# Token pruning, multi-head attention and top-2 mixture-of-experts on audio tokens

A Trainium2 kernel in raw Bass, and a series of changes to it. Each change is traced through the code, then its result is given.

The kernel handles the batch in groups of four items: it scores and ranks tokens, keeps 87 per item, and gathers them as three tiles of 116 rows. Each group then passes through normalisation, a 12-head attention, a second normalisation, and a shared expert plus three routed ones. Each engine runs its own `step`, which overlaps the attention of group g with the expert work of the group before and the preparation of the groups after. Matrix results go through the eight PSUM banks, and buffers such as `xn`, `xs`, `lst` and `lmv` are reused by both normalisations. Only semaphore waits order the engines; `wait` turns a group number into a cumulative count, so each group must contribute a fixed number of increments.

## The inputs

The reference program's inputs, by name, type and shape:

~~~text
x: float32 [128, 125, 192]
L0_tok_gamma: float32 [192]
L0_tok_beta: float32 [192]
L0_tok_w: float32 [192]
L0_tok_b: float32 [1]
L0_attn_w_qkv: float32 [192, 2304]
L0_attn_w_out: float32 [768, 192]
L0_attn_b_out: float32 [192]
L0_ffn_shared_gate: float32 [192, 384]
L0_ffn_shared_up: float32 [192, 384]
L0_ffn_shared_down: float32 [384, 192]
L0_ffn_routed_gate: float32 [3, 192, 384]
L0_ffn_routed_up: float32 [3, 192, 384]
L0_ffn_routed_down: float32 [3, 384, 192]
L0_ffn_router_w: float32 [192, 3]
L0_ffn_routing_bias: float32 [3]
~~~

## The kernel

This version passes the check below. Parts that the changes do not touch are left out, as marked.

~~~python
from contextlib import ExitStack
import concourse.bass as bass
from concourse import mybir
ALU = mybir.AluOpType
ACT = mybir.ActivationFunctionType
F32 = mybir.dt.float32
F32R = mybir.dt.float32r
F16 = mybir.dt.float16
I16 = mybir.dt.int16
U32 = mybir.dt.uint32
AX_X = mybir.AxisListType.X
LN_EPS = 1e-5
HEADS = 12
DH = 64
TOPK = 2
class Group:
    def __init__(self, reg, off=0):
        self.reg, self.off = reg, off
    def __add__(self, n):
        return Group(self.reg, self.off + n)
    def count(self, per, k):
        fixed = self.off * per + k
        return fixed if self.reg is None else self.reg * per + fixed
    def index(self):
        return self.count(1, 0)
def wait(eng, sem, g, per, k):
    v = g.count(per, k)
    if not isinstance(v, int) or v > 0:
        eng.wait_ge(sem, v)
def wait_apart(eng, sem, g, per, k, passed):
    wait(eng, sem, g, per, k)
    eng.sem_inc(passed, 1)
def audio_tower_kernel(nc, x, gamma, beta, tok_w, tok_b, w_qkv, w_out, b_out, sh_gate, sh_up, sh_down,
                       rt_gate, rt_up, rt_down, router_w, routing_bias, out):
    B, N, D = x.shape
    KEEP = int(N * 0.7)
    GB = 4
    NG = B // GB
    TOK = GB * KEEP
    NT = 3
    TT = TOK // NT
    D1 = 128
    D2 = D - D1
    INNER = HEADS * DH
    E = rt_gate.shape[0]
    NE = E + 1
    I = sh_gate.shape[1]
    IC = I // 128
    HC = NE * IC
    QK = 2 * INNER // 128
    OC = INNER // 128
    HU = GB
    UNITS = HEADS
    PH = HEADS // 2
    VH = INNER // 2
    NV = 2 * NT
    NPR = NV + QK
    WC = 3 * INNER + NE * 2 * I
    PIECE = 768
    NPQ = 3 * INNER // PIECE
    NPW = WC // PIECE
    PIECES = [2, 0, 1] + list(range(NPQ, NPW))
    SCALE = DH ** -0.5
    assert TOK % NT == 0 and TOK <= 512 and NE * IC == UNITS and 2 * I == PIECE and E == 3 and TOPK == 2
    PAIRS = [(b, t) for b in range(GB) for t in range(NT)
             if b * KEEP < (t + 1) * TT and (b + 1) * KEEP > t * TT]
    NP = len(PAIRS)
    with ExitStack() as ctx:
        def sb(name, shape, dt=F32):
            return ctx.enter_context(nc.sbuf_tensor(name, shape, dt))
        def sem(name):
            return ctx.enter_context(nc.semaphore(name))
# ... lines 73 to 134 left out
        ps = ctx.enter_context(nc.psum_tensor("ps", [128, 8, 512], F32))
        GU0 = 4
        names = """ld_const ld_bias ld_w0 ld_w1 ld_x st_out ld_small
            c_ident c_mask c_ones c_neg c_gw c_bw c_s0 c_rw w_his w_los_d w_los_p
            f_bn f_aggr f_negmu f_eps f_rstd f_xc f_dot f_scale f_score f_bc f_rank f_rk f_mask
            f_sel f_row f_idx ld_h ld_v hbs
            x_bn x_aggr x_eps x_rstd x_norm x_hi x_lo
            y_bn y_aggr y_eps y_rstd y_norm y_hi y_lo
            xt_pe xev_a xev_d prj prj_a prj_d
            s_pe snmx sexp srec pnm t_pe pte pv_pe oev_a oev_d wo_pe h2s
            yt_pe yev_a yev_d gate_pe up_pe tanhs silus hts dn_pe comb
            passed_d passed_p passed_s
            rdot rz rexp rone rprob rcmp rkeep rden_s cws""".split()
        S = {n: sem("s_" + n) for n in names}
        def bank(k, parts, cols):
            return ps[0:parts, k, 0:cols]
        def qk_chunk(n):
            c, k = divmod(n - NV, 2)
            return OC * k + c
        DVE_OUT = [n for n in range(NPR) if n % 4 == 3]
        ACT_OUT = [n for n in range(NPR) if n % 4 != 3]
        assert all(n < NV or qk_chunk(n) >= OC for n in DVE_OUT)
        def copied(eng, g, n):
            d, a = sum(m <= n for m in DVE_OUT), sum(m <= n for m in ACT_OUT)
            wait(eng, S["prj_a"], g, len(ACT_OUT), a)
            wait(eng, S["prj_d"], g, len(DVE_OUT), d)
        TERMS = [("lo", 0, 0), ("hi", 0, 2), ("lo", 1, 1), ("hi", 1, 1), ("hi", 0, 0)]
        half = {"hi": w_hi, "lo": w_lo}
        CS = 4 * NT
        def tile_and_pair(n):
            return [(0, 0), (1, 0), (0, 1), (1, 1), (2, 0), (2, 1)][n]
        block = ctx.enter_context(nc.Block())
        @block.sync
        def _(sp):
            def bcast(dst, src, done):
                sp.dma_start(dst, src.partition_broadcast(128)).then_inc(S[done], 16)
            def load_x(g):
                v = g.index()
                src = x[v * GB:v * GB + GB] if isinstance(v, int) else x[bass.ds(v * GB, GB), :, :]
                sp.dma_start(xt[:, :, :], src.rearrange("b n d -> n b d")).then_inc(S["ld_x"], 16)
            def load_piece(k):
                if k >= 2:
                    if k - 2 < NPQ:
                        sp.wait_ge(S["w_los_d"], k - 1)
                    else:
                        sp.wait_ge(S["w_los_p"], k - 1 - NPQ)
                if k < NPQ:
                    c = PIECES[k]
# ... lines 183 to 191 left out
            def store(g):
                wait_apart(sp, S["comb"], g, CS, CS, S["passed_s"])
                v = g.index()
                flat = out.rearrange("b k d -> (b k) d")
                dst = flat[v * TOK:(v + 1) * TOK] if isinstance(v, int) else flat[bass.ds(v * TOK, TOK), :]
                sp.dma_start(dst.rearrange("(t q) d -> q t d", t=NT), acc[:, :, :]).then_inc(S["st_out"], 16)
# ... lines 198 to 228 left out
            def step(g, ffn, nxt, nxt2):
                if nxt2:
                    wait_apart(sp, S["f_dot"], g + 1, GB, GB, S["passed_s"])
                    load_x(g + 2)
                if ffn:
                    store(g + -1)
                if nxt:
                    align_v(g + 1)
# ... lines 237 to 245 left out
        def _(pe):
# ... lines 247 to 262 left out
            def to_features(banks, done):
                for k in range(3):
                    for t in range(NT):
                        last = mm(ps[:, banks[k], t * TT:(t + 1) * TT], xs[:, t, 128 * k:128 * (k + 1)].bitcast(F32),
                                  ident[0:TT, 0:TT], start=True, stop=True, is_transpose=True)
                    last.then_inc(done, 1)
            def tokens_to_features(g):
                wait(pe, S["x_hi"], g, 1, 1)
                wait(pe, S["x_lo"], g, 1, 1)
                wait(pe, S["sexp"], g, HU * UNITS, 0)
                wait(pe, S["pte"], g, UNITS, 0)
                to_features((0, 1, 2), S["xt_pe"])
# ... lines 275 to 312 left out
            def scores(g, k):
# ... lines 314 to 319 left out
                for b in range(GB):
                    for odd in range(2):
                        rows, cols = slice(DH * odd, DH * (odd + 1)), slice(KEEP * b, KEEP * (b + 1))
                        last = mm(ps[0:KEEP, odd, cols], qk[rows, k, cols], qk[rows, OC + k, cols], start=True, stop=True)
                last.then_inc(S["s_pe"], 1)
            def transpose_p(g, u):
                wait(pe, S["pnm"], g, UNITS, u + 1)
                if u > 0:
                    wait(pe, S["pte"], g, UNITS, u)
                for b in range(GB):
                    last = mm(ps[0:KEEP, 2, b * KEEP:(b + 1) * KEEP], p[:, u % 4, b, :], ident[0:KEEP, 0:KEEP],
                              start=True, stop=True, is_transpose=True)
                last.then_inc(S["t_pe"], 1)
            def weigh_v(g, k, ranked=False):
                wait(pe, S["pte"], g, UNITS, 2 * k + 2)
                if k == 0:
                    wait(pe, S["ld_v"], g, 16 * NP, 16 * NP)
                if k == 0 and ranked:
                    wait(pe, S["f_idx"], g + 1, 1, 1)
                if k > 0:
                    wait(pe, S["oev_a" if k % 2 else "oev_d"], g, OC // 2, (k + 1) // 2)
                for b in range(GB):
                    for odd in range(2):
                        u = 2 * k + odd
                        last = mm(ps[DH * odd:DH * (odd + 1), 3, b * KEEP:(b + 1) * KEEP], v1[:, b, DH * u:DH * (u + 1)],
                                  pT[:, odd, b, :], start=True, stop=True)
                last.then_inc(S["pv_pe"], 1)
            def gate_up(g, c, projected):
                if c == 0:
                    wait(pe, S["yev_a"], g, 2, 2)
                    wait(pe, S["yev_d"], g, 1, 1)
                    if g.reg is None and g.off == 0:
                        pe.wait_ge(S["w_his"], NPW)
                        pe.wait_ge(S["w_los_p"], NPW - NPQ)
                if c == 0 and not projected:
                    wait(pe, S["comb"], g, CS, 0)
                if c >= 2:
                    wait(pe, S["hts"], g, HC, c - 1)
                e, ic = divmod(c, IC)
                for up in range(2):
                    if c < 2 and projected:
                        m = NPR - 1 - (NPR - 1 - 2 * c - up) % 4
                        copied(pe, g + 1, m)
                    dst = bank(GU0 + 2 * (c % 2) + up, 128, TOK)
                    c0 = 3 * INNER + e * 2 * I + up * I + 128 * ic
                    for k, (hl, wc, xk) in enumerate(TERMS):
                        last = mm(dst, half[hl][:, wc, c0:c0 + 128], yT[:, xk, :], start=(k == 0), stop=(k == 4))
                    last.then_inc(S["up_pe" if up else "gate_pe"], 1)
            def down(g, n):
                t, pair = tile_and_pair(n)
                if n == 0:
                    wait(pe, S["hts"], g, HC, HC - 1)
# ... lines 372 to 377 left out
                for e in range(2):
                    for c in range(IC):
                        ex = 2 * pair + e
                        last = mm(ps[0:TT, GU0 + n % 4, D * e:D * (e + 1)], hT[:, ex * IC + c, TT * t:TT * (t + 1)],
                                  w_down[:, ex, c, :], start=(c == 0), stop=(c == IC - 1))
                last.then_inc(S["dn_pe"], 1)
            def project_out(g, nxt):
                wait(pe, S["oev_a"], g, OC // 2, OC // 2)
                wait(pe, S["oev_d"], g, OC // 2, OC // 2)
                if nxt:
                    wait(pe, S["xev_a"], g + 1, 2, 1)
                else:
                    wait(pe, S["sexp"], g, HU * UNITS, HU * UNITS)
                if g.reg is None and g.off == 0:
                    pe.wait_ge(S["ld_small"], 16 * (1 + NE))
# ... lines 393 to 398 left out
            def experts_to_features(g):
                wait(pe, S["y_hi"], g, 1, 1)
                wait(pe, S["y_lo"], g, 1, 1)
                wait(pe, S["h2s"], g, 2, 2)
                to_features((0, 2, 1), S["yt_pe"])
            def step(g, ffn, nxt, nxt2, attn=True):
                for k in range(PH + 1):
                    if attn and 0 < k < PH:
                        scores(g, k)
                    if nxt and k == 0:
                        select(g + 1)
                    if attn and k >= 1:
                        transpose_p(g, 2 * k - 2)
                    if ffn:
                        gate_up(g + -1, 2 * k, attn) if k < PH else down(g + -1, 0)
                    if attn and k >= 1:
                        transpose_p(g, 2 * k - 1)
                    if ffn:
                        gate_up(g + -1, 2 * k + 1, attn) if k < PH else down(g + -1, 1)
                    if attn and k >= 1:
                        weigh_v(g, k - 1, nxt)
                if nxt:
                    tokens_to_features(g + 1)
                if ffn:
                    for n in range(2, 2 * NT):
                        down(g + -1, n)
                if attn:
                    project_out(g, nxt)
                if nxt:
                    project(g + 1, g + 2 if nxt2 else None, g)
                elif attn:
                    experts_to_features(g)
# ... lines 431 to 443 left out
        @block.scalar
        def _(act):
            af = nc.scalar.activation
            def split_weights(k):
                loads = sum(3 if m < NPQ else 6 for m in range(k % 2, k + 1, 2))
                act.wait_ge(S[f"ld_w{k % 2}"], 16 * loads)
                c = PIECES[k]
                af(w_hi[:, :, PIECE * c:PIECE * (c + 1)], stage[:, k % 2, :, :], ACT.Copy).then_inc(S["w_his"], 1)
            def high_part_tokens(g):
                wait(act, S["x_norm"], g, NT, NT)
                wait(act, S["yt_pe"], g + -1, 3, 0)
                af(xs[:, :, 0:D], xn[:, :, :], ACT.Copy).then_inc(S["x_hi"], 1)
            def high_part_experts(g, nxt):
                wait(act, S["y_norm"], g, NT, NT)
                if nxt:
                    wait(act, S["xt_pe"], g + 1, 3, 3)
                af(xs[:, :, 0:D], xn[:, :, :], ACT.Copy).then_inc(S["y_hi"], 1)
            def centre(g):
                wait(act, S["f_negmu"], g, 1, 1)
                wait(act, S["f_dot"], g, GB, 0)
                for b in range(GB):
                    af(xc[:, b, :], xt[:, b, :], ACT.Identity, bias=neg_mean[:, b:b + 1]).then_inc(S["f_xc"], 1)
            def features(dst, k, bk, src, g, done):
                wait(act, src, g, 3, k + 1)
                af(dst[:, k, :], bank(bk, 128, TOK), ACT.Copy).then_inc(done, 1)
            def projected(g, n):
                wait(act, S["prj"], g, NPR, n + 1)
                if n >= NV:
                    af(qk[:, qk_chunk(n), :], bank(GU0 + n % 4, 128, TOK), ACT.Copy,
                       scale=-SCALE if qk_chunk(n) < OC else 1.0).then_inc(S["prj_a"], 1)
                else:
                    t, f = divmod(n, 2)
                    af(vt[:, t, VH * f:VH * (f + 1)], bank(GU0 + n % 4, TT, VH), ACT.Copy).then_inc(S["prj_a"], 1)
            def exponentials(g, u):
                wait(act, S["snmx"], g, PH, u // 2 + 1)
                if u >= 4:
                    wait(act, S["t_pe"], g, UNITS, u - 3)
                for b in range(GB):
                    af(p[:, u % 4, b, :], ps[0:KEEP, u % 2, b * KEEP:(b + 1) * KEEP], ACT.Exp, scale=-1.0,
                       bias=nmx[:, u // 2 % 2, u % 2, b:b + 1], accum_out=psum[:, u % 4, b:b + 1]).then_inc(S["sexp"], 1)
            def copy_pT(g, u):
                wait(act, S["t_pe"], g, UNITS, u + 1)
                if u >= 2:
                    wait(act, S["pv_pe"], g, PH, u // 2)
                af(pT[:, u % 2, :, :], bank(2, KEEP, HU * KEEP).rearrange("q (a n) -> q a n", a=HU),
                   ACT.Copy).then_inc(S["pte"], 1)
            def tanh_gate(g, c):
                wait(act, S["gate_pe"], g, HC, c + 1)
                if c >= 2:
                    wait(act, S["hts"], g, HC, c - 1)
                af(th[:, c % 2, :], bank(GU0 + 2 * (c % 2), 128, TOK), ACT.Tanh, scale=0.5).then_inc(S["tanhs"], 1)
            def out_features(g, c):
                wait(act, S["pv_pe"], g, PH, c + 1)
                af(oT[:, c, :], bank(3, 128, TOK), ACT.Copy).then_inc(S["oev_a"], 1)
            def router_exp(g):
                wait(act, S["rz"], g, 1, 1)
                af(ez[:, :, :], z[:, :, :], ACT.Exp, scale=-1.0).then_inc(S["rexp"], 1)
            def step(g, ffn, nxt, nxt2, attn=True):
                for k in range(PH + 1):
                    if attn and k >= 1:
                        copy_pT(g, 2 * k - 2)
                    if attn and k < PH:
                        exponentials(g, 2 * k)
                    if ffn and k < PH:
                        tanh_gate(g + -1, 2 * k)
                    if attn and k >= 1:
                        copy_pT(g, 2 * k - 1)
                    if attn and k < PH:
                        exponentials(g, 2 * k + 1)
                    if ffn and k < PH:
                        tanh_gate(g + -1, 2 * k + 1)
                    if attn and k in (1, 3, 5):
                        out_features(g, k - 1)
                    if nxt and k == 5:
                        high_part_tokens(g + 1)
                    if not ffn and k in (0, 1, 3, 5):
                        split_weights(NPQ + (k + 1) // 2)
                if nxt:
                    features(xT, 0, 0, S["xt_pe"], g + 1, S["xev_a"])
                    features(xT, 2, 2, S["xt_pe"], g + 1, S["xev_a"])
                if nxt2:
                    centre(g + 2)
                if nxt:
                    for n in ACT_OUT[0:5]:
                        projected(g + 1, n)
                if attn:
                    high_part_experts(g, nxt)
                if nxt:
                    for n in ACT_OUT[5:10]:
                        projected(g + 1, n)
                if attn:
                    features(yT, 0, 0, S["yt_pe"], g, S["yev_a"])
                    features(yT, 2, 1, S["yt_pe"], g, S["yev_a"])
                if nxt:
                    for n in ACT_OUT[10:]:
                        projected(g + 1, n)
                if attn:
                    router_exp(g)
            first = Group(None)
            centre(first)
            for k in range(NPQ):
                split_weights(k)
            high_part_tokens(first)
            centre(first + 1)
            features(xT, 0, 0, S["xt_pe"], first, S["xev_a"])
            features(xT, 2, 2, S["xt_pe"], first, S["xev_a"])
            for n in ACT_OUT:
                projected(first, n)
            step(first, False, True, True)
            step(first + 1, True, True, True)
# ... lines 554 to 559 left out
        def _(dve):
            v = nc.vector
            def split_low(k):
                dve.wait_ge(S["w_his"], k + 1)
                c = PIECES[k]
                v.tensor_tensor(w_lo[:, :, PIECE * c:PIECE * (c + 1)], stage[:, k % 2, :, :],
                                w_hi[:, :, PIECE * c:PIECE * (c + 1)].bitcast(F32), ALU.subtract).then_inc(S["w_los_d"], 1)
            def score_stats(g):
                wait(dve, S["ld_x"], g, 16, 16)
                for b in range(GB):
                    v.bn_stats(bst[:, b, :], xt[:, b, :]).then_inc(S["f_bn"], 1)
                wait(dve, S["f_bn"], g, GB, GB)
                wait_apart(dve, S["f_eps"], g, 1, 0, S["passed_d"])
                for b in range(GB):
                    v.bn_aggr(mv[:, b, :], bst[:, b, :]).then_inc(S["f_aggr"], 1)
                wait(dve, S["f_aggr"], g, GB, GB)
                wait(dve, S["f_xc"], g, GB, 0)
                v.tensor_scalar(neg_mean[:, :], mv[:, :, 0], -1.0, None, ALU.mult).then_inc(S["f_negmu"], 1)
            def score_dots(g):
                for b in range(GB):
                    wait(dve, S["f_xc"], g, GB, b + 1)
                    v.tensor_tensor_reduce(out=xc[:, b, :], in0=xc[:, b, :], in1=gw[0:N, :], scale=1.0, scalar=0.0,
                                           op0=ALU.mult, op1=ALU.add, accum_out=score[:, 0, b:b + 1]).then_inc(S["f_dot"], 1)
                wait(dve, S["f_dot"], g, GB, GB)
                wait(dve, S["f_rstd"], g, 1, 1)
                v.tensor_tensor(score[:, 1, :], score[:, 0, :], rstd[:, :], ALU.mult).then_inc(S["f_scale"], 1)
                wait(dve, S["f_scale"], g, 1, 1)
                v.tensor_scalar(score[:, 2, :], score[:, 1, :], score0[0:N, 0:1], None, ALU.add).then_inc(S["f_score"], 1)
            def rank(g, b):
                wait(dve, S["f_bc"], g, 1, 1)
                row = ps[0:N, 3, b * N:(b + 1) * N]
                s = score[:, 2, b:b + 1]
                wait(dve, S["f_rank"], g, 2 * GB, 2 * b - 1)
                v.tensor_scalar(junk[:, 0, :], row, s, None, ALU.is_gt, ALU.add,
                                accum_out=rk[:, 0, b:b + 1]).then_inc(S["f_rank"], 1)
                wait(dve, S["f_rank"], g, 2 * GB, 2 * b)
                v.scalar_tensor_tensor(out=junk[:, 1, :], in0=row, scalar=s, in1=earlier[:, :], op0=ALU.is_equal,
                                       op1=ALU.mult, accum_out=rk[:, 1, b:b + 1]).then_inc(S["f_rank"], 1)
            def masks(g):
                wait(dve, S["f_rank"], g, 2 * GB, 2 * GB)
                v.tensor_tensor(rk[:, 2, :], rk[:, 0, :], rk[:, 1, :], ALU.add).then_inc(S["f_rk"], 1)
                wait(dve, S["f_rk"], g, 3, 1)
                v.tensor_scalar(rk[:, 3, :], rk[:, 2, :], float(KEEP), 4096.0, ALU.is_ge, ALU.mult).then_inc(S["f_rk"], 1)
                wait(dve, S["f_rk"], g, 3, 2)
                v.tensor_tensor(rk[:, 3, :], rk[:, 3, :], rk[:, 2, :], ALU.add).then_inc(S["f_rk"], 1)
                wait(dve, S["f_rk"], g, 3, 3)
                wait(dve, S["f_sel"], g, 1, 0)
                for b in range(GB):
                    mine = [n for n, (c, t) in enumerate(PAIRS) if c == b]
                    a, z_ = mine[0], mine[-1] + 1
                    v.tensor_scalar(mask[:, a:z_, :], place[:, a:z_, :], rk[:, 3, b:b + 1], None,
                                    ALU.is_equal).then_inc(S["f_mask"], 1)
            def kept_numbers(g):
                wait(dve, S["f_sel"], g, 1, 1)
                wait(dve, S["f_row"], g, 1, 1)
                wait(dve, S["ld_h"], g, 16 * NT, 0)
                v.tensor_tensor(idx[:, :], ps[0:TT, 3, 0:4 * NT].rearrange("q (t c) -> q t c", c=4)[:, :, 0], row0[:, :],
                                ALU.add).then_inc(S["f_idx"], 1)
                wait(dve, S["f_idx"], g, 1, 1)
                v.tensor_scalar(row0[:, :], row0[:, :], float(GB * N), None, ALU.add).then_inc(S["f_row"], 1)
            def ln_stats(src, g, k):
                for t in range(NT):
                    ln_tile_stats(src, k, t)
                ln_moments(g, k)
            def ln_tile_stats(src, k, t):
                v.bn_stats(lst[:, t, :], src[:, t, :]).then_inc(S[k + "_bn"], 1)
            def ln_moments(g, k):
                wait_apart(dve, S[k + "_bn"], g, NT, NT, S["passed_d"])
                for t in range(NT):
                    v.bn_aggr(lmv[:, t, :], lst[:, t, :]).then_inc(S[k + "_aggr"], 1)
            def normalise(src, g, k, other, split):
                wait_to_normalise(g, k, other, split)
                for t in range(NT):
                    normalise_tile(src, k, t)
            def wait_to_normalise(g, k, other, split):
                wait(dve, S[k + "_rstd"], g, 1, 1)
                wait(dve, S[other + "_hi"], split, 1, 1)
                wait(dve, S[other + "_lo"], split, 1, 1)
            def normalise_tile(src, k, t):
                v.tensor_scalar(xn[:, t, :], src[:, t, :], lmv[:, t, 0:1], lrs[:, t:t + 1], ALU.subtract,
                                ALU.mult).then_inc(S[k + "_norm"], 1)
            def features(dst, bk, src, g, done):
                wait(dve, src, g, 3, 2)
                v.tensor_copy(dst[:, 1, :], bank(bk, 128, TOK)).then_inc(done, 1)
            def projected(g, n):
                wait(dve, S["prj"], g, NPR, n + 1)
                if n >= NV:
                    v.tensor_copy(qk[:, qk_chunk(n), :], bank(GU0 + n % 4, 128, TOK)).then_inc(S["prj_d"], 1)
                else:
                    t, f = divmod(n, 2)
                    v.tensor_copy(vt[:, t, VH * f:VH * (f + 1)], bank(GU0 + n % 4, TT, VH)).then_inc(S["prj_d"], 1)
            def row_max(g, k):
                wait(dve, S["s_pe"], g, PH, k + 1)
                if k >= 2:
                    wait(dve, S["sexp"], g, HU * UNITS, 2 * HU * (k - 1))
                v.tensor_reduce(nmx[:, k % 2, :, :], ps[0:KEEP, 0:2, 0:HU * KEEP].rearrange("q o (a m) -> q o a m", a=HU),
                                AX_X, ALU.min).then_inc(S["snmx"], 1)
            def normalise_weights(g, u):
                wait(dve, S["sexp"], g, HU * UNITS, HU * (u + 1))
                v.reciprocal(rsum[:, u % 4, :], psum[:, u % 4, :]).then_inc(S["srec"], 1)
                wait(dve, S["srec"], g, UNITS, u + 1)
                v.tensor_tensor(p[:, u % 4, :, :], p[:, u % 4, :, :],
                                rsum[:, u % 4, :].unsqueeze(2).to_broadcast([KEEP, HU, KEEP]),
                                ALU.mult).then_inc(S["pnm"], 1)
            def gated(g, c):
                wait(dve, S["tanhs"], g, HC, c + 1)
                t = th[:, c % 2, :]
                v.scalar_tensor_tensor(out=t, in0=t, scalar=1.0, in1=bank(GU0 + 2 * (c % 2), 128, TOK), op0=ALU.add,
                                       op1=ALU.mult).then_inc(S["silus"], 1)
            def hidden(g, c):
                wait(dve, S["silus"], g, HC, c + 1)
                wait(dve, S["up_pe"], g, HC, c + 1)
                v.scalar_tensor_tensor(out=hT[:, c, :], in0=th[:, c % 2, :], scalar=0.5,
                                       in1=bank(GU0 + 2 * (c % 2) + 1, 128, TOK),
                                       op0=ALU.mult, op1=ALU.mult).then_inc(S["hts"], 1)
            def out_features(g, c):
                wait(dve, S["pv_pe"], g, PH, c + 1)
                v.tensor_copy(oT[:, c, :], bank(3, 128, TOK)).then_inc(S["oev_d"], 1)
            def combine(g, n):
                t, pair = tile_and_pair(n)
                if n == 0:
                    wait(dve, S["cws"], g, 1, 1)
                    wait(dve, S["st_out"], g, 16, 0)
                wait(dve, S["dn_pe"], g, 2 * NT, n + 1)
                bk = ps[0:TT, GU0 + n % 4, :]
                a = acc[:, t, :]
                def mine(k):
                    wait(dve, S["comb"], g, CS, k)
                before = [i for i in range(n) if tile_and_pair(i)[0] == t]
                if pair == 0:
                    v.tensor_tensor(a, bk[:, 0:D], h2[:, t, :], ALU.add).then_inc(S["comb"], 1)
                    mine(2 * n + 1)
                    v.scalar_tensor_tensor(out=a, in0=bk[:, D:2 * D], scalar=cw[:, t, 0:1], in1=a, op0=ALU.mult,
                                           op1=ALU.add).then_inc(S["comb"], 1)
                else:
                    mine(2 * before[0] + 2)
                    v.scalar_tensor_tensor(out=a, in0=bk[:, 0:D], scalar=cw[:, t, 1:2], in1=a, op0=ALU.mult,
                                           op1=ALU.add).then_inc(S["comb"], 1)
                    mine(2 * n + 1)
                    v.scalar_tensor_tensor(out=a, in0=bk[:, D:2 * D], scalar=cw[:, t, 2:3], in1=a, op0=ALU.mult,
                                           op1=ALU.add).then_inc(S["comb"], 1)
            def residual(g):
                wait(dve, S["hbs"], g, 1, 1)
                wait(dve, S["wo_pe"], g, 2, 1)
                v.tensor_tensor(h2[:, 0:2, :], ps[0:TT, 3, 0:2 * D].rearrange("q (t d) -> q t d", t=2), hb[:, 0:2, :],
                                ALU.add).then_inc(S["h2s"], 1)
                wait(dve, S["wo_pe"], g, 2, 2)
                v.tensor_tensor(h2[:, 2, :], ps[0:TT, 0, 0:D], hb[:, 2, :], ALU.add).then_inc(S["h2s"], 1)
                wait(dve, S["h2s"], g, 2, 2)
            def router_dots(g, t):
                if t == 0:
                    wait(dve, S["y_norm"], g, NT, NT)
                for e in range(E):
                    n = t * E + e
                    wait(dve, S["rdot"], g, E * NT, n - E + 1)
                    v.tensor_tensor_reduce(out=rjunk[:, e, :], in0=xn[:, t, :], in1=w_router[0:TT, e, :], scale=1.0,
                                           scalar=0.0, op0=ALU.mult, op1=ALU.add,
                                           accum_out=z[:, t, e:e + 1]).then_inc(S["rdot"], 1)
            def router_logits(g):
                wait(dve, S["rdot"], g, E * NT, E * NT)
                v.tensor_tensor(z[:, :, :], z[:, :, :], bias_r[0:TT, :].unsqueeze(1).to_broadcast([TT, NT, E]),
                                ALU.add).then_inc(S["rz"], 1)
            def router_probs(g):
                wait(dve, S["rexp"], g, 1, 1)
                v.tensor_scalar(ez[:, :, :], ez[:, :, :], 1.0, None, ALU.add).then_inc(S["rone"], 1)
                wait(dve, S["rone"], g, 1, 1)
                v.reciprocal(pr[:, :, :], ez[:, :, :]).then_inc(S["rprob"], 1)
            def router_share(g):
                wait(dve, S["rkeep"], g, 4, 4)
                v.reciprocal(rden[:, :], den[:, :, 1]).then_inc(S["rden_s"], 1)
            def step(g, ffn, nxt, nxt2, attn=True):
                for k in range(PH + 1):
# ... lines 732 to 744 left out
                        gated(g + -1, 2 * k)
                    if attn and k in (3, 5):
                        out_features(g, k - 2)
                    if ffn and k < PH:
                        hidden(g + -1, 2 * k)
                    if k == (2 if attn else 0) and (g.reg is not None or g.off > 0):
                        router_share(g + -1)
                    if attn and k < PH:
                        normalise_weights(g, 2 * k + 1)
                    if nxt and k == 1:
                        wait(dve, S["ld_h"], g + 1, 16 * NT, 16 * NT)
                    if nxt and k in (1, 2, 3):
                        ln_tile_stats(h, "x", k - 1)
                    if nxt and k == 3:
                        ln_moments(g + 1, "x")
                    if nxt and k == 4:
                        wait_to_normalise(g + 1, "x", "y", g + -1)
                        normalise_tile(h, "x", 0)
                        normalise_tile(h, "x", 1)
                    if nxt and k == 5:
                        normalise_tile(h, "x", 2)
                if ffn:
                    combine(g + -1, 0)
                if attn:
                    out_features(g, OC - 1)
                if ffn:
                    combine(g + -1, 1)
                if nxt:
                    features(xT, 1, S["xt_pe"], g + 1, S["xev_d"])
                if nxt2:
# ... lines 775 to 810 left out
                if nxt2:
                    masks(g + 2)
            dve.wait_ge(S["ld_const"], 16 * 4)
            v.tensor_tensor(gw[:, :], gw[:, :], wrow[:, :], ALU.mult).then_inc(S["c_gw"], 1)
            v.tensor_tensor_reduce(out=brow[:, :], in0=brow[:, :], in1=wrow[:, :], scale=1.0, scalar=0.0, op0=ALU.mult,
                                   op1=ALU.add, accum_out=score0[:, 0:1]).then_inc(S["c_bw"], 1)
            dve.wait_ge(S["c_bw"], 1)
            v.tensor_tensor(score0[:, 0:1], score0[:, 0:1], score0[:, 1:2], ALU.add).then_inc(S["c_s0"], 1)
            first = Group(None)
            dve.wait_ge(S["c_gw"], 1)
            dve.wait_ge(S["c_s0"], 1)
            score_stats(first)
            score_dots(first)
            dve.wait_ge(S["c_mask"], 2 + NP + 1)
            for b in range(GB):
                rank(first, b)
            masks(first)
            v.memset(row0[:, :], 0.0).then_inc(S["f_row"], 1)
            kept_numbers(first)
            split_low(0)
            split_low(1)
            dve.wait_ge(S["ld_bias"], 48)
            for e in range(E):
                v.tensor_copy(w_router[0:TT, e, :], rjunk[:, :, :].rearrange("q e d -> q (e d)")
                              .rearrange("q (d e) -> q d e", e=E)[:, :, e]).then_inc(S["c_rw"], 1)
            dve.wait_ge(S["c_rw"], E)
            split_low(2)
            dve.wait_ge(S["ld_h"], 16 * NT)
            ln_stats(h, first, "x")
            normalise(h, first, "x", "y", first + -1)
            score_stats(first + 1)
            features(xT, 1, S["xt_pe"], first, S["xev_d"])
            score_dots(first + 1)
            for n in DVE_OUT:
                projected(first, n)
                if n == 11:
# ... lines 847 to 857 left out
        def _(pool):
# ... lines 859 to 862 left out
            q.memset(eps[:, :], LN_EPS).then_inc(S["c_neg"], 1)
            pool.wait_ge(S["c_ident"], 1)
            q.affine_select(out=ident[:, :], in_=ident[:, :], compare_op=ALU.not_equal, fill=1.0, base=0,
                            pattern=[[-1, 128]], channel_multiplier=1).then_inc(S["c_ident"], 1)
            pool.wait_ge(S["c_mask"], 1)
            q.affine_select(out=earlier[:, :], in_=earlier[:, :], compare_op=ALU.is_gt, fill=0.0, base=0,
                            pattern=[[-1, N]], channel_multiplier=1).then_inc(S["c_mask"], 1)
# ... lines 870 to 872 left out
            q.iota(token[:, :], pattern=[[N, GB]], base=0, channel_multiplier=1,
                   allow_small_or_imprecise_dtypes=True).then_inc(S["c_mask"], 1)
            pool.wait_ge(S["c_neg"], 2)
            def score_rstd(g):
                wait(pool, S["f_aggr"], g, GB, GB)
                wait(pool, S["f_scale"], g, 1, 0)
                q.tensor_tensor(rstd[:, :], mv[:, :, 1], eps[0:N, 0:GB], ALU.add).then_inc(S["f_eps"], 1)
                wait(pool, S["f_eps"], g, 1, 1)
                q.tensor_tensor(rstd[:, :], rstd[:, :], neg_half[0:N, 0:GB], ALU.pow).then_inc(S["f_rstd"], 1)
            def ln_rstd(g, k):
                wait(pool, S[k + "_aggr"], g, NT, NT)
                q.tensor_tensor(lrs[:, :], lmv[:, :, 1], eps[0:TT, 0:NT], ALU.add).then_inc(S[k + "_eps"], 1)
                wait(pool, S[k + "_eps"], g, 1, 1)
                q.tensor_tensor(lrs[:, :], lrs[:, :], neg_half[0:TT, 0:NT], ALU.pow).then_inc(S[k + "_rstd"], 1)
            def low_part(g, k):
                wait(pool, S[k + "_hi"], g, 1, 1)
                q.tensor_tensor(xs[:, :, D:D + D2], xn[:, :, D1:D], xs[:, :, D1:D].bitcast(F32), ALU.subtract)
                q.tensor_tensor(xs[:, :, 2 * 128:3 * 128], xn[:, :, 0:D1], xs[:, :, 0:D1].bitcast(F32),
                                ALU.subtract).then_inc(S[k + "_lo"], 1)
            def gather(g):
                wait(pool, S["f_idx"], g, 1, 1)
                wait(pool, S["hbs"], g, 1, 0)
                wait_apart(pool, S["x_norm"], g, NT, 0, S["passed_p"])
                for t in range(NT):
                    pool.indirect_dma_start(h[:, t, :], None, x.rearrange("b n d -> (b n) d"),
                                            bass.IndirectOffsetOnAxis(ap=idx[:, t:t + 1], axis=0)).then_inc(S["ld_h"], 16)
            def residual_bias(g):
                wait(pool, S["ld_h"], g, 16 * NT, 16 * NT)
                wait(pool, S["h2s"], g, 2, 0)
                q.tensor_tensor(hb[:, :, :], h[:, :, :], bias_o[0:TT, :].unsqueeze(1).to_broadcast([TT, NT, D]),
                                ALU.add).then_inc(S["hbs"], 1)
            def router_pick(g):
                wait(pool, S["rprob"], g, 1, 1)
                wait(pool, S["comb"], g, CS, 0)
                p0, p1, p2 = (pr[:, :, e] for e in range(E))
                q.tensor_tensor(cmp[:, :, 0], p0, p1, ALU.subtract)
                q.tensor_tensor(cmp[:, :, 1], p0, p2, ALU.subtract)
                q.tensor_tensor(cmp[:, :, 2], p1, p2, ALU.subtract).then_inc(S["rcmp"], 1)
                wait_apart(pool, S["rcmp"], g, 4, 1, S["passed_p"])
                q.tensor_scalar(cmp[:, :, 0:3], cmp[:, :, 0:3], 0.0, None, ALU.is_ge).then_inc(S["rcmp"], 1)
                wait_apart(pool, S["rcmp"], g, 4, 2, S["passed_p"])
                q.tensor_scalar(cmp[:, :, 3:6], cmp[:, :, 0:3], -1.0, 1.0, ALU.mult, ALU.add).then_inc(S["rcmp"], 1)
                wait(pool, S["rcmp"], g, 4, 3)
                q.tensor_tensor(keep[:, :, 0], cmp[:, :, 3], cmp[:, :, 4], ALU.mult)
                q.tensor_tensor(keep[:, :, 1], cmp[:, :, 0], cmp[:, :, 5], ALU.mult)
                q.tensor_tensor(keep[:, :, 2], cmp[:, :, 1], cmp[:, :, 2], ALU.mult).then_inc(S["rcmp"], 1)
                wait_apart(pool, S["rcmp"], g, 4, 4, S["passed_p"])
                q.tensor_scalar(keep[:, :, :], keep[:, :, :], -1.0, 1.0, ALU.mult, ALU.add).then_inc(S["rkeep"], 1)
                wait(pool, S["rkeep"], g, 4, 1)
                q.tensor_tensor(keep[:, :, :], keep[:, :, :], pr[:, :, :], ALU.mult).then_inc(S["rkeep"], 1)
                wait(pool, S["rkeep"], g, 4, 2)
                q.tensor_tensor(den[:, :, 0], keep[:, :, 0], keep[:, :, 1], ALU.add).then_inc(S["rkeep"], 1)
                wait(pool, S["rkeep"], g, 4, 3)
                q.tensor_tensor(den[:, :, 1], den[:, :, 0], keep[:, :, 2], ALU.add).then_inc(S["rkeep"], 1)
                wait(pool, S["rden_s"], g, 1, 1)
                q.tensor_tensor(cw[:, :, :], keep[:, :, :], rden[:, :].unsqueeze(2).to_broadcast([TT, NT, E]),
                                ALU.mult).then_inc(S["cws"], 1)
            def split_low(k):
                pool.wait_ge(S["w_his"], k + 1)
                c = PIECES[k]
                q.tensor_tensor(w_lo[:, :, PIECE * c:PIECE * (c + 1)], stage[:, k % 2, :, :],
                                w_hi[:, :, PIECE * c:PIECE * (c + 1)].bitcast(F32), ALU.subtract).then_inc(S["w_los_p"], 1)
            def step(g, ffn, nxt, nxt2, attn=True):
                if nxt:
                    gather(g + 1)
                if ffn:
                    router_pick(g + -1)
                else:
                    split_low(NPQ)
                    split_low(NPQ + 1)
                if nxt:
                    ln_rstd(g + 1, "x")
                if not ffn:
                    split_low(NPQ + 2)
                if nxt:
                    low_part(g + 1, "x")
                if not ffn:
                    split_low(NPQ + 3)
                if nxt2:
                    score_rstd(g + 2)
                if attn:
                    ln_rstd(g, "y")
                if nxt:
                    residual_bias(g + 1)
                if attn:
                    low_part(g, "y")
# ... lines 959 to 973 left out
_INS = ['x', 'L0_tok_gamma', 'L0_tok_beta', 'L0_tok_w', 'L0_tok_b', 'L0_attn_w_qkv', 'L0_attn_w_out', 'L0_attn_b_out',
        'L0_ffn_shared_gate', 'L0_ffn_shared_up', 'L0_ffn_shared_down', 'L0_ffn_routed_gate', 'L0_ffn_routed_up',
        'L0_ffn_routed_down', 'L0_ffn_router_w', 'L0_ffn_routing_bias']
_OUTS = [((128, 87, 192), 'float32')]
def kernel(**inputs):
# ... lines 979 to 984 left out
    for name in _INS:
        a = _np.ascontiguousarray(inputs[name])
        arrays[f"in_{name}_dram"] = a
        args.append(nc.dram_tensor(f"in_{name}_dram", a.shape, _mybir.dt.from_np(a.dtype), kind="ExternalInput").ap())
    for i, (shape, dtype) in enumerate(_OUTS):
        dt = _mybir.dt.from_np(_np.dtype(dtype))
        args.append(nc.dram_tensor(f"out_{i}_dram", shape, dt, kind="ExternalOutput").ap())
# ... lines 992 to 995 left out
~~~

## The check

Each version is built for the chip and then run in the instruction-level simulator with its race detector on. The run must end, and the outputs must be finite and agree with the reference within bounds. A version can fail by a data race (a PSUM bank conflict among them), a semaphore race, a deadlock, NaN or inf, wrong values, a read of memory that it has not written, or a refusal by the build. The simulator fills memory that was never written with NaN and refuses most reads of bytes that still belong to an earlier tile.

## Change 1, to the kernel above

~~~diff
--- before.py
+++ after.py
@@ -751,18 +751,11 @@
                         router_share(g + -1)
                     if attn and k < PH:
                         normalise_weights(g, 2 * k + 1)
-                    if nxt and k == 1:
+                    if nxt and k == 2:
                         wait(dve, S["ld_h"], g + 1, 16 * NT, 16 * NT)
-                    if nxt and k in (1, 2, 3):
-                        ln_tile_stats(h, "x", k - 1)
+                        ln_stats(h, g + 1, "x")
                     if nxt and k == 3:
-                        ln_moments(g + 1, "x")
-                    if nxt and k == 4:
-                        wait_to_normalise(g + 1, "x", "y", g + -1)
-                        normalise_tile(h, "x", 0)
-                        normalise_tile(h, "x", 1)
-                    if nxt and k == 5:
-                        normalise_tile(h, "x", 2)
+                        normalise(h, g + 1, "x", "y", g + -1)
                 if ffn:
                     combine(g + -1, 0)
                 if attn:
~~~

The vector engine's `step` now takes all of the next group's token statistics with `ln_stats` at `k == 2` and calls `normalise` at `k == 3`, instead of spreading both over five iterations. Two things are to be checked: whether everything the Pool engine needs before `x_rstd` is signalled ahead of the wait in `normalise`, and whether earlier readers of `lst`, `lmv` and `xn` have finished before they are overwritten.

`normalise` opens, through `wait_to_normalise`, with `wait(dve, S[k + "_rstd"], g, 1, 1)`. On Pool, `ln_rstd(g + 1, "x")` stands behind `gather(g + 1)` and `router_pick(g + -1)` and needs `x_aggr` 3. `ln_stats` issues those three `bn_aggr` at `k == 2`, after the `ld_h` wait. `router_pick` needs `rden_s`, which `router_share(g + -1)` gives in the same trip, above the new call. In the first step Pool needs `w_his` 5 instead; `normalise_weights(g, 5)` at `k == 2` already waits for `exponentials(g, 5)`, which ACT issues behind `split_weights(4)`. Nothing from `k == 3` on is needed.

`y_rstd` follows `y_aggr` 3 and Pool's read of `lmv`, and `router_dots` waits for all `y_norm` counts, so `lst` and `lmv` are free. `router_share` waits for `rkeep` 4, behind `rprob`, `rexp`, `rz` and so `rdot` 9: the router has read `xn`. `normalise` itself waits for `y_hi` and `y_lo`. In the first step those counts are 0, but the vector engine has waited for `xt_pe` 2, which follows `x_lo` and `x_hi` and, through `x_hi`, all `x_norm` counts of the first group.

Verdict: it passes the check.

Result: the version passed the check.

## Change 2, to the kernel above

~~~diff
--- before.py
+++ after.py
@@ -450,11 +450,11 @@
                 c = PIECES[k]
                 af(w_hi[:, :, PIECE * c:PIECE * (c + 1)], stage[:, k % 2, :, :], ACT.Copy).then_inc(S["w_his"], 1)
             def high_part_tokens(g):
-                wait(act, S["x_norm"], g, NT, NT)
+                wait(act, S["x_norm"], g, 1, 1)
                 wait(act, S["yt_pe"], g + -1, 3, 0)
                 af(xs[:, :, 0:D], xn[:, :, :], ACT.Copy).then_inc(S["x_hi"], 1)
             def high_part_experts(g, nxt):
-                wait(act, S["y_norm"], g, NT, NT)
+                wait(act, S["y_norm"], g, 1, 1)
                 if nxt:
                     wait(act, S["xt_pe"], g + 1, 3, 3)
                 af(xs[:, :, 0:D], xn[:, :, :], ACT.Copy).then_inc(S["y_hi"], 1)
@@ -514,7 +514,7 @@
                         tanh_gate(g + -1, 2 * k + 1)
                     if attn and k in (1, 3, 5):
                         out_features(g, k - 1)
-                    if nxt and k == 5:
+                    if nxt and k == 4:
                         high_part_tokens(g + 1)
                     if not ffn and k in (0, 1, 3, 5):
                         split_weights(NPQ + (k + 1) // 2)
~~~

The scalar engine's high-part copies now wait for one `x_norm` or `y_norm` count per group instead of `NT`, and `high_part_tokens` moves from `k == 5` to `k == 4`. Two things are to be checked: whether the awaited counts imply that all `NT` tiles of `xn` are written, and whether the wait at `k == 4` is met without work the scalar engine does later.

`normalise_tile` ends in `.then_inc(S[k + "_norm"], 1)`, so a group adds three counts, one per tile. For `high_part_tokens(first)` the new `wait(act, S["x_norm"], g, 1, 1)` asks for 0 * 1 + 1 = 1, which tile 0 alone supplies. The copy behind it reads `xn[:, :, :]`, all three tiles, while the vector engine may still be writing tiles 1 and 2. No other wait on ACT covers those writes. `y_norm` has the same defect, but the prologue's `high_part_tokens(first)` runs before any `step`, so the read of tile 1 is met first.

At `k == 4` the call concerns `first + 1` in the first step and asks for 2. The first group has already left 3, so the wait passes with no work of the current trip and closes no circle. It also orders nothing: the vector engine writes tiles 0 and 1 at its own `k == 4` and tile 2 at `k == 5`, behind `normalise_weights(g, 11)`. Here ACT can copy before any new tile exists.

Verdict: it fails with a data race.

Result: the version failed with a data race.

~~~text
RaceCondition: Single-core race (core 0)
READ(xn) without proper synchronization with prior op WRITE(xn) which is DVE instruction #55, but this READ is only synchronized with DVE instructions through #54.
Prior Instruction I-4277 : DVE TensorScalarPtr out=[dt.float32@xn_set+192:[[576, 116], [1, 192]]] in=[dt.float32@h_set+192:[[576, 116], [1, 192]], dt.float32@lmv_set+2:[[6, 116], [1, 1]], dt.float32@lrs_set+1:[[3, 116], [1, 1]]] op0=AluOpType.subtract reverse0=False op1=AluOpType.mult reverse1=False apply_transpose=False is_tensor_scalar_addr=False is_scalar_tensor_tensor=False is_tensor_tensor_scan=False negate_second_output=False  update:S[s_x_norm]++1
[cut]
~~~

## Change 3, on top of change 1

This one passes the check and is taken as given; later changes start from it.

~~~diff
--- before.py
+++ after.py
@@ -351,15 +351,14 @@
                     if g.reg is None and g.off == 0:
                         pe.wait_ge(S["w_his"], NPW)
                         pe.wait_ge(S["w_los_p"], NPW - NPQ)
+                if c == 0 and projected:
+                    copied(pe, g + 1, NPR - 1)
                 if c == 0 and not projected:
                     wait(pe, S["comb"], g, CS, 0)
                 if c >= 2:
                     wait(pe, S["hts"], g, HC, c - 1)
                 e, ic = divmod(c, IC)
                 for up in range(2):
-                    if c < 2 and projected:
-                        m = NPR - 1 - (NPR - 1 - 2 * c - up) % 4
-                        copied(pe, g + 1, m)
                     dst = bank(GU0 + 2 * (c % 2) + up, 128, TOK)
                     c0 = 3 * INNER + e * 2 * I + up * I + 128 * ic
                     for k, (hl, wc, xk) in enumerate(TERMS):
@@ -450,11 +449,11 @@
                 c = PIECES[k]
                 af(w_hi[:, :, PIECE * c:PIECE * (c + 1)], stage[:, k % 2, :, :], ACT.Copy).then_inc(S["w_his"], 1)
             def high_part_tokens(g):
-                wait(act, S["x_norm"], g, NT, NT)
+                wait(act, S["x_norm"], g, 1, 1)
                 wait(act, S["yt_pe"], g + -1, 3, 0)
                 af(xs[:, :, 0:D], xn[:, :, :], ACT.Copy).then_inc(S["x_hi"], 1)
             def high_part_experts(g, nxt):
-                wait(act, S["y_norm"], g, NT, NT)
+                wait(act, S["y_norm"], g, 1, 1)
                 if nxt:
                     wait(act, S["xt_pe"], g + 1, 3, 3)
                 af(xs[:, :, 0:D], xn[:, :, :], ACT.Copy).then_inc(S["y_hi"], 1)
@@ -514,7 +513,7 @@
                         tanh_gate(g + -1, 2 * k + 1)
                     if attn and k in (1, 3, 5):
                         out_features(g, k - 1)
-                    if nxt and k == 5:
+                    if nxt and k == 4:
                         high_part_tokens(g + 1)
                     if not ffn and k in (0, 1, 3, 5):
                         split_weights(NPQ + (k + 1) // 2)
@@ -540,8 +539,9 @@
                 if attn:
                     router_exp(g)
             first = Group(None)
+            split_weights(0)
             centre(first)
-            for k in range(NPQ):
+            for k in range(1, NPQ):
                 split_weights(k)
             high_part_tokens(first)
             centre(first + 1)
@@ -619,25 +619,18 @@
                 v.tensor_scalar(row0[:, :], row0[:, :], float(GB * N), None, ALU.add).then_inc(S["f_row"], 1)
             def ln_stats(src, g, k):
                 for t in range(NT):
-                    ln_tile_stats(src, k, t)
-                ln_moments(g, k)
-            def ln_tile_stats(src, k, t):
-                v.bn_stats(lst[:, t, :], src[:, t, :]).then_inc(S[k + "_bn"], 1)
-            def ln_moments(g, k):
+                    v.bn_stats(lst[:, t, :], src[:, t, :]).then_inc(S[k + "_bn"], 1)
                 wait_apart(dve, S[k + "_bn"], g, NT, NT, S["passed_d"])
                 for t in range(NT):
                     v.bn_aggr(lmv[:, t, :], lst[:, t, :]).then_inc(S[k + "_aggr"], 1)
             def normalise(src, g, k, other, split):
-                wait_to_normalise(g, k, other, split)
-                for t in range(NT):
-                    normalise_tile(src, k, t)
-            def wait_to_normalise(g, k, other, split):
                 wait(dve, S[k + "_rstd"], g, 1, 1)
                 wait(dve, S[other + "_hi"], split, 1, 1)
                 wait(dve, S[other + "_lo"], split, 1, 1)
-            def normalise_tile(src, k, t):
-                v.tensor_scalar(xn[:, t, :], src[:, t, :], lmv[:, t, 0:1], lrs[:, t:t + 1], ALU.subtract,
-                                ALU.mult).then_inc(S[k + "_norm"], 1)
+                for t in range(NT):
+                    last = v.tensor_scalar(xn[:, t, :], src[:, t, :], lmv[:, t, 0:1], lrs[:, t:t + 1],
+                                           ALU.subtract, ALU.mult)
+                last.then_inc(S[k + "_norm"], 1)
             def features(dst, bk, src, g, done):
                 wait(dve, src, g, 3, 2)
                 v.tensor_copy(dst[:, 1, :], bank(bk, 128, TOK)).then_inc(done, 1)
@@ -708,7 +701,7 @@
                 wait(dve, S["h2s"], g, 2, 2)
             def router_dots(g, t):
                 if t == 0:
-                    wait(dve, S["y_norm"], g, NT, NT)
+                    wait(dve, S["y_norm"], g, 1, 1)
                 for e in range(E):
                     n = t * E + e
                     wait(dve, S["rdot"], g, E * NT, n - E + 1)
@@ -810,24 +803,25 @@
             dve.wait_ge(S["c_bw"], 1)
             v.tensor_tensor(score0[:, 0:1], score0[:, 0:1], score0[:, 1:2], ALU.add).then_inc(S["c_s0"], 1)
             first = Group(None)
+            dve.wait_ge(S["ld_bias"], 48)
+            for e in range(E):
+                v.tensor_copy(w_router[0:TT, e, :], rjunk[:, :, :].rearrange("q e d -> q (e d)")
+                              .rearrange("q (d e) -> q d e", e=E)[:, :, e]).then_inc(S["c_rw"], 1)
+            dve.wait_ge(S["c_rw"], E)
             dve.wait_ge(S["c_gw"], 1)
             dve.wait_ge(S["c_s0"], 1)
             score_stats(first)
+            split_low(0)
             score_dots(first)
+            split_low(1)
             dve.wait_ge(S["c_mask"], 2 + NP + 1)
             for b in range(GB):
                 rank(first, b)
             masks(first)
             v.memset(row0[:, :], 0.0).then_inc(S["f_row"], 1)
             kept_numbers(first)
-            split_low(0)
-            split_low(1)
-            dve.wait_ge(S["ld_bias"], 48)
-            for e in range(E):
-                v.tensor_copy(w_router[0:TT, e, :], rjunk[:, :, :].rearrange("q e d -> q (e d)")
-                              .rearrange("q (d e) -> q d e", e=E)[:, :, e]).then_inc(S["c_rw"], 1)
-            dve.wait_ge(S["c_rw"], E)
-            split_low(2)
+            for k in range(2, NPQ):
+                split_low(k)
             dve.wait_ge(S["ld_h"], 16 * NT)
             ln_stats(h, first, "x")
             normalise(h, first, "x", "y", first + -1)
@@ -885,7 +879,7 @@
             def gather(g):
                 wait(pool, S["f_idx"], g, 1, 1)
                 wait(pool, S["hbs"], g, 1, 0)
-                wait_apart(pool, S["x_norm"], g, NT, 0, S["passed_p"])
+                wait_apart(pool, S["x_norm"], g, 1, 0, S["passed_p"])
                 for t in range(NT):
                     pool.indirect_dma_start(h[:, t, :], None, x.rearrange("b n d -> (b n) d"),
                                             bass.IndirectOffsetOnAxis(ap=idx[:, t:t + 1], axis=0)).then_inc(S["ld_h"], 16)
~~~

## Change 4, on top of change 3

~~~diff
--- before.py
+++ after.py
@@ -539,9 +539,8 @@
                 if attn:
                     router_exp(g)
             first = Group(None)
-            split_weights(0)
             centre(first)
-            for k in range(1, NPQ):
+            for k in range(NPQ):
                 split_weights(k)
             high_part_tokens(first)
             centre(first + 1)
~~~

In the scalar engine's prologue, `split_weights(0)` moves back behind `centre(first)`, into the loop over all `NPQ` pieces. Two things are to be checked: whether the vector engine signals `f_negmu` for `centre(first)` before it waits on `w_his` in `split_low(0)`, and whether the loads that SP holds back for `w_los_d` include nothing needed before `split_weights(0)`.

In the vector prologue `score_stats(first)` stands above `split_low(0)`. Its waits are `ld_x` 16, `f_bn` 4 and `f_aggr` 4, with `f_eps` and `f_xc` at 0, and it ends by incrementing `f_negmu`; none of these needs `w_his`. `centre(first)` asks for `f_negmu` 1 and `f_dot` 0, so ACT issues its four copies and goes on to `split_weights(0)`, which supplies the `w_his` 1 that `split_low(0)` waits for. The four `f_xc` counts come from copies issued ahead of that, so `score_dots(first)` behind `split_low(0)` gets them.

`load_piece` waits for `w_los_d` under `if k >= 2`; piece 2 needs count 1, which `split_low(0)` gives. What `split_weights(0)` newly has in front of it is `f_negmu`, and with it `ld_const`, `ld_bias` and `ld_x`. The vector engine waits for these three above `split_low(0)` in the version it starts from as well, so the first `w_los_d` count already depended on them and the diff adds no load. The loop still takes pieces 0, 1, 2, so each `w_his` count names the same piece.

Verdict: it passes the check.

Result: the version passed the check.
